# Dynamic convolution, instance normalisation and 8x8 frequency-domain patch attention with residuals

A Trainium2 kernel in raw Bass, and a series of changes to it. Each change is traced through the code, then its result is given.

The first phase goes through the images in pairs: it forms instance statistics, softmax attention weights and a sigmoid gate, runs a 3x3 dynamic convolution from `x3`, adds it to `xq`, and stores the sum to `x2_d` and an fp16 high and low split of its normalised form to `xn_d`. The second phase goes through half images: it builds 10x10 windows around 8x8 patches, multiplies the patches' spectra, transforms back, normalises, gates with a depthwise convolution and adds the residual from `x2_d`. Both phases share one SBUF `arena`, so the second reuses the words of the first, and eight PSUM banks change roles between them. Each engine has its own instruction stream, and only semaphores order the streams, many of them with thresholds that grow with the image or unit number. DMA completions add 16 and compute instructions add 1.

## The inputs

The reference program's inputs, by name, type and shape:

~~~text
x: float32 [16, 32, 128, 128]
L0_conv_att_w1: float32 [17, 32]
L0_conv_bn_gamma: float32 [17]
L0_conv_bn_beta: float32 [17]
L0_conv_att_w2: float32 [4, 17]
L0_conv_weight: float32 [4, 32, 1, 3, 3]
L0_conv_conv1_w: float32 [32, 32]
L0_conv_conv1_b: float32 [32]
L1_conv_w_hidden: float32 [192, 32]
L1_conv_w_dw: float32 [192, 1, 3, 3]
L1_conv_norm_w: float32 [64]
L1_conv_norm_b: float32 [64]
L1_conv_w_out: float32 [32, 64]
~~~

## The kernel

This version passes the check below.

~~~python
from contextlib import ExitStack
import numpy as np
import concourse.bass as bass
from concourse import mybir
EPS = 1e-5
TEMPERATURE = 30.0
X_SCALE = 256.0
TINY = 1e-30
def constants():
    p = np.arange(128)
    same_channel = (p[:, None] % 32 == p[None, :] % 32).astype(np.float32)
    out = {"identity": np.eye(128, dtype=np.float32), "quarter_mean": same_channel / 4,
           "image_mean": same_channel / (4 * 4096)}
    group = np.zeros((128, 32), np.float32)
    for g in range(3):
        group[32 * g:32 * g + 32, g] = 1
    out["tap_group"] = group
    support = np.zeros((32, 130, 128), np.float32)
    support[0, 1:129, 1:] = 1
    support[1, 1:129, :] = 1
    support[2, 1:129, :127] = 1
    support[3] = 1
    out["support"] = support.reshape(32, 130 * 128)
    u, v = np.meshgrid(np.arange(8), np.arange(8), indexing="ij")
    u, v = u.ravel(), v.ravel()
    spectra = np.zeros((9, 3, 64, 10, 10), np.float64)
    for dy in range(3):
        for dx in range(3):
            for y in range(8):
                for x in range(8):
                    a = 2 * np.pi * ((u * y + v * x) % 8) / 8
                    spectra[3 * dy + dx, :, :, y + dy, x + dx] = [np.cos(a), np.sin(a), np.cos(a) + np.sin(a)]
    out["spectra"] = spectra.reshape(9, 192 * 100).astype(np.float32)
    a = 2 * np.pi * ((u[:, None] * u[None, :] + v[:, None] * v[None, :]) % 8) / 8
    out["inverse"] = (np.concatenate([np.cos(a) + np.sin(a), np.sin(a) - np.cos(a)]) / 64).astype(np.float32)
    return out
def build(nc, t, out):
    f32, f16 = mybir.dt.float32, mybir.dt.float16
    ALU, ACT, X_AXIS = mybir.AluOpType, mybir.ActivationFunctionType, mybir.AxisListType.X
    x = t["x"]
    NB, C, H, W = x.shape
    PIX = H * W
    Q = 4
    QPIX = PIX // Q
    NCH = QPIX // 512
    WP = W + 2
    HALF = H // 2 + 2
    WIN = 100
    LAST = 2 * NB - 1
    def dram(name, shape, dt):
        return nc.dram_tensor(name, shape, dt, kind="Internal").ap()
    x2_d = dram("x2_d", [NB, C, PIX], f32)
    xn_d = dram("xn_d", [NB, 2, C, H + 2, WP], f16)
    ctx = ExitStack()
    with ctx:
        def sb(name, cols, dt=f32, rows=128):
            return ctx.enter_context(nc.sbuf_tensor(name, [rows, cols], dt))[:, :]
        banks = [ctx.enter_context(nc.psum_tensor(f"bank{i}", [128, 512], f32))[:, :] for i in range(8)]
        sems = {}
        def sem(name):
            if name not in sems:
                sems[name] = ctx.enter_context(nc.semaphore(name))
            return sems[name]
        def need(eng, name, value):
            if not isinstance(value, int) or value > 0:
                eng.wait_ge(sem(name), value)
        def at(ap, offset, *dims):
            return bass.AP(tensor=ap.tensor, offset=ap.offset + offset, ap=[ap.ap[0]] + [list(d) for d in dims])
        WORDS = 53200
        arena = sb("arena", WORDS)
        top = [0]
        def take(cols, dt=f32):
            words = cols if dt == f32 else (cols + 1) // 2
            a = arena[:, top[0]:top[0] + words]
            top[0] += words
            assert top[0] <= WORDS, top[0]
            return a if dt == f32 else a.bitcast(dt)
        small = {n: take(t[n].shape[1]) for n in ("identity", "inverse", "w_out")}
        ident = small["identity"]
        hidden_w = take(128, f16)
        v_w = take(9 * 64, f16)
        powers = take(16)
        tiny = {n: take(c) for n, c in (("v_scale", 1), ("v_shift", 1), ("sums", 16), ("neg_mu", 16),
                                        ("sq_sums", 16), ("var_eps", 16), ("rstd", 16))}
        phases = top[0]
        x3 = [take((H + 2) * W) for _ in range(2)]
        xq = [take(QPIX) for _ in range(2)]
        xnf = take(QPIX)
        xh, xl = take(QPIX // W * WP, f16), take(QPIX // W * WP, f16)
        prep_qk, prep_v = xnf[:, 0:128], xnf[:, 128:128 + 9 * 128]
        small |= {n: take(t[n].shape[1]) for n in
                  ("quarter_mean", "image_mean", "tap_group", "w1", "w2", "dyn_w", "conv1", "bias_row", "gamma", "beta",
                   "hidden_qk", "dw_qk", "hidden_v", "dw_v", "norm_w", "norm_b")}
        quarter_mean, image_mean = small["quarter_mean"], small["image_mean"]
        ones_row = take(128)
        conv_w = [take(96) for s in range(2)]
        mean_w = take(32)
        st1, st2 = take(6 * NCH), take(6 * NCH)
        tiny |= {n: take(c) for n, c in (
            ("mv1", 2), ("mean1", 1), ("dev1", 1), ("varq1", 1), ("ve1", 1), ("rstd1", 1), ("shift1", 1),
            ("mv2", 2), ("mean2", 1), ("dev2", 1), ("varq2", 1), ("ve2", 1), ("rstd2", 1), ("scale2", 1), ("shift2", 1),
            ("xnsum", 1), ("pooled", 1), ("hid", 1), ("hid_relu", 1), ("neg_max", 1), ("neg_max_t", 1), ("exps", 4),
            ("exp_sum", 1), ("exp_inv", 1), ("att", 4), ("att_all", 4), ("gate_exp", 1), ("gate_den", 1), ("gate", 1),
            ("chan_scale", 1), ("agg", 3), ("gammas", 1), ("qk_max", 1), ("qk_inv", 1), ("qk_back", 1),
            ("v_max", 1), ("v_inv", 1), ("d_max", 1), ("d_inv", 1), ("v_back", 1), ("dw_qk_s", 9), ("dw_v_n", 9))}
        phase_a_end = top[0]
        top[0] = phases
        hwin = take(128 * 128)
        Y = take(64 * 64)
        spec = arena[:, phases:phases + 192 * WIN]
        G = take(128 * 128)
        xs = [take(HALF * WP, f16) for _ in range(2)]
        q_sb = [take(512) for _ in range(2)]
        squares = arena[:, top[0] - 1024:top[0]]
        prod = [take(512) for _ in range(2)]
        gated = [take(512) for _ in range(2)]
        res = take(2048)
        win_at = top[0]
        win = [take(1632, f16) for _ in range(2)]
        dw_t = arena[:, max(win_at, phase_a_end):max(win_at, phase_a_end) + 128]
        assert max(win_at, phase_a_end) + 128 <= win_at + 800
        block = ctx.enter_context(nc.Block())
        def batch(pair, odd):
            return 2 * pair + odd, pair, odd
        @block.sync
        def _(sp):
            for name in small:
                rows = t[name].shape[0]
                sp.dma_start(small[name][0:rows, :], t[name]).then_inc(sem("small_in"), 16)
            def load_x3(b, n, s):
                flat = x[b].rearrange("c h w -> c (h w)")
                sp.dma_start(x3[s][0:32, W + 1:W + PIX], flat[:, 0:PIX - 1]).then_inc(sem(f"x3_in{s}"), 16)
                sp.dma_start(x3[s][32:64, W:W + PIX], flat).then_inc(sem(f"x3_in{s}"), 16)
                sp.dma_start(x3[s][64:96, W:W + PIX - 1], flat[:, 1:PIX]).then_inc(sem(f"x3_in{s}"), 16)
            def load_xq(b, n, s):
                flat = x[b].rearrange("c h w -> c (h w)")
                for q in range(Q):
                    sp.dma_start(xq[s][32 * q:32 * q + 32, :], flat[:, q * QPIX:(q + 1) * QPIX]).then_inc(sem(f"xq_in{s}"), 16)
            def store_a(b, n, s, more):
                need(sp, "x2_ready", NCH * (b + 1))
                for q in range(Q):
                    sp.dma_start(x2_d[b, :, q * QPIX:(q + 1) * QPIX], xq[s][32 * q:32 * q + 32, :]).then_inc(sem(f"x2_out{s}"), 16)
                if more is not None:
                    load_x3(*more)
                need(sp, "xl_ready", b + 1)
                for part, buf in ((0, xh), (1, xl)):
                    for q in range(Q):
                        sp.dma_start(xn_d[b, part, :, 1 + q * (H // Q):1 + (q + 1) * (H // Q), :].rearrange("c h w -> c (h w)"),
                                     buf[32 * q:32 * q + 32, :]).then_inc(sem("xn_out"), 16)
                if more is not None:
                    need(sp, f"x2_out{s}", 64 * (n + 1))
                    load_xq(*more)
            for s in range(2):
                load_xq(*batch(0, s))
                need(sp, "x3_zero", 2)
                load_x3(*batch(0, s))
                sp.dma_start(x3[s][96:128, :], t["support"]).then_inc(sem("support_in"), 16)
            images = xn_d.rearrange("b g c h w -> (b g c) h w").rearrange("(p e) h w -> p e h w", p=128)
            need(sp, "pads_zero", 2)
            for row in (0, H + 1):
                sp.dma_start(images[:, :, row, :], xh[:, 0:NB // 2 * WP].rearrange("p (e w) -> p e w", w=WP)).then_inc(sem("rows_out"), 16)
            with sp.Fori(0, NB // 2 - 1) as pair:
                for s in range(2):
                    store_a(*batch(pair, s), batch(pair + 1, s))
            for s in range(2):
                store_a(*batch(NB // 2 - 1, s), None)
            need(sp, "x2_out0", 64 * NB // 2)
            need(sp, "x2_out1", 64 * NB // 2)
            need(sp, "xn_out", 128 * NB)
            need(sp, "rows_out", 32)
            need(sp, "xl_ready", NB)
            sp.dma_start(spec[0:9, :], t["spectra"]).then_inc(sem("spectra_in"), 16)
            def load_xs(b, half):
                for g in range(4):
                    src = xn_d[b, g % 2, :, half * (H // 2):half * (H // 2) + HALF, :].rearrange("c h w -> c (h w)")
                    sp.dma_start(xs[half][32 * g:32 * g + 32, :], src).then_inc(sem(f"xs_in{half}"), 16)
            def image_rows(base, b, half, jr, s):
                first = (half * 8 + 2 * s + jr) * 8 * W
                return base[b, :, half * (PIX // 2):(half + 1) * (PIX // 2)].rearrange(
                    "c (l r) -> c l r", l=2)[:, :, first - half * (PIX // 2):first - half * (PIX // 2) + 8 * W]
            def load_res(b, half):
                for jr in range(2):
                    for s in range(2):
                        p0 = 64 * jr + 32 * s
                        sp.dma_start(res[p0:p0 + 32, :].rearrange("p (l r) -> p l r", l=2),
                                     image_rows(x2_d, b, half, jr, s)).then_inc(sem("res_in"), 16)
            def store_res(b, half):
                for jr in range(2):
                    for s in range(2):
                        p0 = 64 * jr + 32 * s
                        sp.dma_start(image_rows(out.rearrange("b c h w -> b c (h w)"), b, half, jr, s),
                                     res[p0:p0 + 32, :].rearrange("p (l r) -> p l r", l=2)).then_inc(sem("out_stored"), 16)
            load_xs(0, 0)
            load_xs(0, 1)
            load_res(0, 0)
            def unit_dma(u, prev, here, nxt):
                need(sp, "v_mm", 8 * u)
                if nxt is not None:
                    load_xs(*nxt)
                need(sp, "res_done", 4 * u)
                store_res(*prev)
                need(sp, "out_stored", 64 * u)
                if here is not None:
                    load_res(*here)
            with sp.Fori(0, NB - 1) as b:
                unit_dma(2 * b + 1, (b, 0), (b, 1), (b + 1, 0))
                unit_dma(2 * b + 2, (b, 1), (b + 1, 0), (b + 1, 1))
            unit_dma(LAST, (NB - 1, 0), (NB - 1, 1), None)
            unit_dma(LAST + 1, (NB - 1, 1), None, None)
            need(sp, "out_stored", 64 * 2 * NB)
        @block.gpsimd
        def _(pool):
            for s in range(2):
                pool.memset(x3[s][0:96, :], 0.0).then_inc(sem("x3_zero"), 1)
            pool.memset(xh.bitcast(f32), 0.0).then_inc(sem("pads_zero"), 1)
            pool.memset(xl.bitcast(f32), 0.0).then_inc(sem("pads_zero"), 1)
            pool.memset(powers, -0.5).then_inc(sem("pool_consts"), 1)
            pool.memset(ones_row, 1.0).then_inc(sem("pool_consts"), 1)
            need(pool, "pool_consts", 2)
            def root(b, k):
                need(pool, f"ve{k}", b + 1)
                pool.tensor_tensor(tiny[f"rstd{k}"], tiny[f"ve{k}"], powers[:, 0:1], ALU.pow).then_inc(sem(f"rstd{k}"), 1)
                need(pool, f"rstd{k}", b + 1)
            root(0, 1)
            root(1, 1)
            with pool.Fori(0, NB // 2 - 1) as pair:
                root(2 * pair, 2)
                root(2 * pair + 2, 1)
                root(2 * pair + 1, 2)
                root(2 * pair + 3, 1)
            root(NB - 2, 2)
            root(NB - 1, 2)
            need(pool, "xl_ready", NB)
            for s in range(2):
                pool.memset(win[s][:, 16 * WIN:1632].bitcast(f32), 0.0).then_inc(sem("win_room"), 1)
            need(pool, "win_room", 2)
            def roots(u):
                for k in range(4):
                    need(pool, "var_eps", 4 * u + k + 1)
                    pool.tensor_tensor(tiny["rstd"], tiny["var_eps"], powers, ALU.pow).then_inc(sem("root"), 1)
                    need(pool, "root", 4 * u + k + 1)
            with pool.Fori(0, 2 * NB) as u:
                roots(u)
        @block.tensor
        def _(pe):
            stats_bank, corr_bank = banks[4], banks[5]
            need(pe, "small_in", 16 * len(small))
            need(pe, "pool_consts", 2)
            need(pe, "prep_qk", 1)
            pe.transpose(banks[6][:, 0:128], prep_qk, ident)
            pe.transpose(banks[6][0:9, 128:256], tiny["dw_qk_s"], ident).then_inc(sem("qk_t"), 1)
            need(pe, "prep_v", 1)
            for tap in range(9):
                dst = banks[7][:, 64 * tap:64 * tap + 64] if tap < 8 else banks[0][:, 0:64]
                last = pe.transpose(dst, prep_v[0:64, 128 * tap:128 * tap + 128], ident[0:64, 0:64])
            last.then_inc(sem("v_t"), 1)
            need(pe, "low_parts", 1)
            def moments(b, k):
                need(pe, f"mv{k}", b + 1)
                pe.matmul(stats_bank[:, 0:1], quarter_mean, tiny[f"mv{k}"][:, 0:1], start=True, stop=True).then_inc(sem(f"mean_mm{k}"), 1)
                need(pe, f"varq{k}", b + 1)
                pe.matmul(stats_bank[:, 1:2], quarter_mean, tiny[f"varq{k}"], start=True, stop=True).then_inc(sem(f"var_mm{k}"), 1)
            def weights(b, n, s):
                moments(b, 1)
                need(pe, "xnsum", b + 1)
                pe.matmul(stats_bank[:, 2:3], image_mean, tiny["xnsum"], start=True, stop=True).then_inc(sem("pooled_mm"), 1)
                need(pe, "pooled", b + 1)
                pe.matmul(stats_bank[:, 3:4], small["w1"], tiny["pooled"], start=True, stop=True).then_inc(sem("hid_mm"), 1)
                need(pe, "hid_relu", b + 1)
                pe.matmul(stats_bank[0:1, 4:8], tiny["hid_relu"], small["w2"], start=True, stop=True).then_inc(sem("logit_mm"), 1)
                need(pe, "att", b + 1)
                pe.matmul(stats_bank[:, 8:12], ones_row[0:1, :], tiny["att"][0:1, :], start=True, stop=True).then_inc(sem("att_mm"), 1)
                need(pe, "mean_w", b + 1)
                pe.matmul(corr_bank[96:128, 0:96], mean_w[0:96, :], conv_w[s][0:96, :], start=True, stop=False)
                pe.matmul(corr_bank[96:128, 0:96], ident[0:96, 0:32], small["bias_row"][0:96, :], start=False, stop=True).then_inc(sem("corr_mm"), 1)
            def conv(b, n, s):
                need(pe, "conv_w", b + 1)
                need(pe, "edges", 2 * (b + 1))
                need(pe, "support_in", 32)
                for k in range(NCH):
                    need(pe, "x2_ready", NCH * b + k - 3)
                    for q in range(Q):
                        for dy in range(3):
                            row = q * (H // Q) + 4 * k + dy
                            mm = pe.matmul(banks[k % 4][32 * q:32 * q + 32, :], conv_w[s][:, 32 * dy:32 * dy + 32],
                                           x3[s][:, row * W:row * W + 512], start=dy == 0, stop=dy == 2)
                    mm.then_inc(sem("conv_mm"), 1)
            def slot(b, n, s, after):
                moments(b - 1, 2)
                conv(b, n, s)
                if after is not None:
                    weights(*after)
            weights(*batch(0, 0))
            conv(*batch(0, 0))
            weights(*batch(0, 1))
            with pe.Fori(0, NB // 2 - 1) as pair:
                slot(*batch(pair, 1), batch(pair + 1, 0))
                slot(*batch(pair + 1, 0), batch(pair + 1, 1))
            slot(*batch(NB // 2 - 1, 1), None)
            moments(NB - 1, 2)
            need(pe, "spectra_in", 16)
            for m0 in range(0, 192, 8):
                need(pe, "g_ready", m0 // 8 - 3)
                for m in range(m0, m0 + 8):
                    chans = dw_t[0:9, 64:128] if m < 128 else dw_t[0:9, 0:64]
                    mm = pe.matmul(banks[m0 // 8 % 4][0:WIN, 64 * (m - m0):64 * (m - m0) + 64],
                                   spec[0:9, WIN * m:WIN * m + WIN], chans, start=True, stop=True)
                mm.then_inc(sem("g_mm"), 1)
            need(pe, "g_ready", 24)
            t_bank, f_bank, i_bank = banks[4], banks[6], banks[7]
            v_banks = [banks[5], banks[7]]
            def hidden_group(u, g):
                if g % 4 == 0:
                    need(pe, "win_ready", 8 * u + g // 4 + 1)
                if g < 4:
                    need(pe, "q_copied", 16 * u)
                    need(pe, "prod_ready", 16 * u)
                need(pe, "h_ready", 32 * u + g - 3)
                w = win[g // 4 % 2]
                for i in range(4):
                    first = (4 * (g % 4) + i) * WIN
                    mm = pe.matmul(banks[g % 4][:, 128 * i:128 * i + 128], w[:, first:first + 128], hidden_w,
                                   start=True, stop=True)
                mm.then_inc(sem("hidden_mm"), 1)
            def v_chunk(u, half, k, jr, between):
                need(pe, "gated", 8 * u + max(2 * k + jr - 1, 0))
                if k == 0:
                    need(pe, "y_ready", 8 * (u + 1))
                for s in range(2):
                    for tap in range(9):
                        dy, dx = tap // 3, tap % 3
                        row = 8 * (2 * s + jr) + dy
                        mm = pe.matmul(v_banks[jr][64 * s:64 * s + 64, :], v_w[:, 64 * tap:64 * tap + 64],
                                       at(xs[half], row * WP + 32 * k + dx, [32 * WP, 2], [WP, 8], [1, 32]),
                                       start=tap == 0, stop=tap == 8)
                        if (9 * s + tap) % 4 == 3:
                            between()
                mm.then_inc(sem("v_mm"), 1)
            def turn(u, k, jr):
                need(pe, "y_norm", 4 * u + k + 1)
                need(pe, "t_copied", 8 * u + 2 * k + jr)
                for i in range(4):
                    tr = pe.transpose(t_bank[:, 128 * i:128 * i + 128],
                                      at(Y, 8 * k + 4 * jr + i, [32, 128]), ident)
                tr.then_inc(sem("turned"), 1)
            def project(u, k):
                need(pe, "res_done", 4 * u + k)
                for jr in range(2):
                    need(pe, "gated", 8 * u + 2 * k + jr + 1)
                    mm = pe.matmul(f_bank[64 * jr:64 * jr + 64, :], small["w_out"], gated[jr], start=True, stop=True)
                mm.then_inc(sem("project_mm"), 1)
            def front(u, half, tail):
                groups = iter(range(32 if u is not None else 0))
                def between():
                    g = next(groups, None)
                    if g is not None:
                        hidden_group(u, g)
                for k in range(4):
                    if tail is None:
                        for _ in range(8):
                            between()
                        continue
                    for jr in range(2):
                        v_chunk(tail, 1 - half, k, jr, between)
                    if k > 0:
                        project(tail, k - 1)
                    for jr in range(2):
                        turn(tail, k, jr)
            def spectral(u, tail):
                def inverse(n):
                    need(pe, "prod_ready", 16 * u + n + 1)
                    if n % 2 == 0:
                        need(pe, "y_ready", 8 * u + n // 2)
                    if n == 0 and tail is not None:
                        need(pe, "gated", 8 * u)
                    for lam in range(2):
                        mm = pe.matmul(i_bank[64 * lam:64 * lam + 64, 256 * (n % 2):256 * (n % 2) + 256], small["inverse"],
                                       at(prod[n % 2], 64 * lam, [128, 4], [1, 64]), start=True, stop=True)
                    mm.then_inc(sem("inverse_mm"), 1)
                need(pe, "h_ready", 32 * (u + 1))
                for n in range(16):
                    for name, first, bank, free in (("q_mm", 0, banks[n % 2], "q_copied"), ("k_mm", 64, banks[2 + n % 2], "prod_ready")):
                        need(pe, free, 16 * u + n - 1)
                        for i in range(4):
                            ch = first + 4 * n + i
                            mm = pe.matmul(bank[:, 128 * i:128 * i + 128], G[0:WIN, 128 * ch:128 * ch + 128],
                                           hwin[0:WIN, 128 * ch:128 * ch + 128], start=True, stop=True)
                        mm.then_inc(sem(name), 1)
                    if n == 1 and tail is not None:
                        project(tail, 3)
                    if n > 0:
                        inverse(n - 1)
                inverse(15)
            front(0, 0, None)
            spectral(0, None)
            with pe.Fori(0, NB - 1) as b:
                for half in (1, 0):
                    u = 2 * b + 2 - half
                    front(u, half, u - 1)
                    spectral(u, u - 1)
            front(LAST, 1, LAST - 1)
            spectral(LAST, LAST - 1)
            front(None, 0, LAST)
            project(LAST, 3)
        @block.scalar
        def _(act):
            def copy(dst, src, name):
                act.activation(dst, src, ACT.Copy).then_inc(sem(name), 1)
            need(act, "qk_t", 1)
            copy(hidden_w, banks[6][:, 0:128], "hidden_hi")
            copy(dw_t[0:9, :], banks[6][0:9, 128:256], "dw_t")
            need(act, "v_t", 1)
            act.activation(v_w[:, 0:512], banks[7], ACT.Copy)
            copy(v_w[:, 512:576], banks[0][:, 0:64], "v_hi")
            def weights(b, n, s):
                need(act, "shift1", b + 1)
                need(act, f"xq_in{s}", 64 * (n + 1))
                act.activation(xnf, xq[s], ACT.Identity, bias=tiny["shift1"], scale=tiny["rstd1"],
                               accum_out=tiny["xnsum"]).then_inc(sem("xnsum"), 1)
                need(act, "pooled", b + 1)
                act.activation(tiny["gate_exp"], tiny["pooled"], ACT.Exp, scale=-1.0).then_inc(sem("gate_exp"), 1)
                need(act, "neg_max_t", b + 1)
                act.activation(tiny["exps"][0:1, :], stats_psum[0:1, 4:8], ACT.Exp, scale=1.0 / TEMPERATURE,
                               bias=tiny["neg_max_t"][0:1, :], accum_out=tiny["exp_sum"][0:1, :]).then_inc(sem("exps"), 1)
            def normalise(b, n, s):
                need(act, "shift2", b + 1)
                need(act, "xn_out", 128 * b)
                rows = lambda a: a.rearrange("p (h w) -> p h w", w=W)
                padded = xh.rearrange("p (h w) -> p h w", w=WP)[:, :, 1:W + 1]
                act.activation(padded, rows(xq[s]), ACT.Identity, bias=tiny["shift2"], scale=tiny["scale2"]).then_inc(sem("xh_ready"), 1)
                need(act, "xnsum", b + 2 if not (isinstance(b, int) and b >= NB - 1) else NB)
                act.activation(xnf, xq[s], ACT.Identity, bias=tiny["shift2"], scale=tiny["scale2"]).then_inc(sem("xnf_ready"), 1)
            stats_psum = banks[4]
            weights(*batch(0, 0))
            need(act, "rows_out", 32)
            weights(*batch(0, 1))
            with act.Fori(0, NB // 2 - 1) as pair:
                for s in range(2):
                    normalise(*batch(pair, s))
                    weights(*batch(pair + 1, s))
            normalise(*batch(NB // 2 - 1, 0))
            normalise(*batch(NB // 2 - 1, 1))
            g_rows = G.rearrange("p (c m) -> p c m", m=128)
            for i in range(24):
                need(act, "g_mm", i + 1)
                src = banks[i % 4][0:WIN, :].rearrange("p (m c) -> p c m", m=8)
                if i < 16:
                    act.activation(g_rows[0:WIN, 64:128, 8 * i:8 * i + 8], src, ACT.Copy).then_inc(sem("g_ready"), 1)
                else:
                    act.activation(g_rows[0:WIN, 0:64, 8 * i - 128:8 * i - 120], src, ACT.Copy)
                    act.activation(g_rows[0:WIN, 0:64, 8 * i - 64:8 * i - 56], src, ACT.Copy).then_inc(sem("g_ready"), 1)
            h_rows = hwin.rearrange("p (c j) -> p c j", j=128)
            Y_out = Y.rearrange("p (s c j) -> p c s j", s=2, j=32)
            Y_sq = Y.rearrange("p (s c j) -> p s c j", s=2, j=32)
            def windows_out(u, g):
                pr, k = g // 4, g % 4
                first = 64 * (pr // 4) + 32 * (pr // 2 % 2) + 8 * k + 4 * (pr % 2)
                need(act, "hidden_mm", 32 * u + g + 1)
                act.activation(h_rows[0:WIN, :, first:first + 4],
                               banks[g % 4][0:WIN, :].rearrange("p (i c) -> p c i", i=4), ACT.Copy).then_inc(sem("h_ready"), 1)
            def square(u, k):
                need(act, "y_centred", 4 * u + k + 1)
                if k > 0:
                    need(act, "sq_sums", 4 * u + k)
                act.activation(squares.rearrange("p (s c j) -> p s c j", s=2, j=8), Y_sq[:, :, :, 8 * k:8 * k + 8],
                               ACT.Square).then_inc(sem("squared"), 1)
            def turned_out(u, k, jr):
                need(act, "turned", 8 * u + 2 * k + jr + 1)
                need(act, "project_mm", 4 * u + k)
                for lam in range(2):
                    ins = act.activation(at(gated[jr], 256 * lam, [32, 8], [8, 4], [1, 8]),
                                         at(banks[4], 64 * lam, [8, 8], [128, 4], [1, 8]), ACT.Identity,
                                         bias=tiny["v_shift"], scale=tiny["v_scale"])
                ins.then_inc(sem("t_copied"), 1)
            def front(u, tail):
                groups = iter(range(32 if u is not None else 0))
                def some(n):
                    for _ in range(n):
                        g = next(groups, None)
                        if g is not None:
                            windows_out(u, g)
                for k in range(4):
                    if tail is None:
                        some(8)
                        continue
                    some(3)
                    if k == 0:
                        square(tail, 0)
                    some(3)
                    if k < 3:
                        square(tail, k + 1)
                    some(2)
                    for jr in range(2):
                        turned_out(tail, k, jr)
            def spectral(u):
                for n in range(16):
                    need(act, "q_mm", 16 * u + n + 1)
                    need(act, "prod_ready", 16 * u + n - 1)
                    copy(q_sb[n % 2], banks[n % 2], "q_copied")
                    if n % 2 == 1 and n >= 3:
                        inverse_out(u, n // 2 - 1)
                inverse_out(u, 7)
            def inverse_out(u, e):
                need(act, "inverse_mm", 16 * u + 2 * e + 2)
                act.activation(Y_out[:, 8 * e:8 * e + 8, :, :], banks[7].rearrange("p (c s j) -> p c s j", s=2, j=32),
                               ACT.Copy).then_inc(sem("y_ready"), 1)
            front(0, None)
            spectral(0)
            with act.Fori(0, NB - 1) as b:
                for half in (1, 0):
                    u = 2 * b + 2 - half
                    front(u, u - 1)
                    spectral(u)
            front(LAST, LAST - 1)
            spectral(LAST)
            front(None, LAST)
        @block.vector
        def _(dve):
            def step(ins, name):
                ins.then_inc(sem(name), 1)
            def link(ins, name, value):
                ins.then_inc(sem(name), 1)
                dve.wait_ge(sem(name), value)
            T = tiny
            need(dve, "small_in", 16 * len(small))
            need(dve, "pads_zero", 2)
            link(dve.tensor_scalar(T["gammas"], small["gamma"], float(1 / np.sqrt(np.float32(1 + EPS))), None, ALU.mult), "prep", 1)
            link(dve.tensor_reduce(T["qk_max"], small["hidden_qk"], X_AXIS, ALU.max, apply_absolute_value=True), "prep", 2)
            link(dve.tensor_scalar(T["qk_max"], T["qk_max"], TINY, None, ALU.max), "prep", 3)
            link(dve.reciprocal(T["qk_inv"], T["qk_max"]), "prep", 4)
            link(dve.tensor_scalar(T["qk_back"], T["qk_max"], 1 / X_SCALE, None, ALU.mult), "prep", 5)
            for g in range(4):
                link(dve.tensor_scalar(prep_qk[:, 32 * g:32 * g + 32], small["hidden_qk"], T["qk_inv"], None, ALU.mult), "prep", 6 + g)
            link(dve.tensor_scalar(T["dw_qk_s"], small["dw_qk"], T["qk_back"], None, ALU.mult), "prep_qk", 1)
            link(dve.tensor_reduce(T["v_max"], small["hidden_v"], X_AXIS, ALU.max, apply_absolute_value=True), "prep", 10)
            link(dve.tensor_scalar(T["v_max"], T["v_max"], TINY, None, ALU.max), "prep", 11)
            link(dve.reciprocal(T["v_inv"], T["v_max"]), "prep", 12)
            link(dve.tensor_reduce(T["d_max"], small["dw_v"], X_AXIS, ALU.max, apply_absolute_value=True), "prep", 13)
            link(dve.tensor_scalar(T["d_max"], T["d_max"], TINY, None, ALU.max), "prep", 14)
            link(dve.reciprocal(T["d_inv"], T["d_max"]), "prep", 15)
            link(dve.tensor_scalar(T["dw_v_n"], small["dw_v"], T["d_inv"], None, ALU.mult), "prep", 16)
            for tap in range(9):
                for g in range(4):
                    ins = dve.tensor_scalar(prep_v[:, 128 * tap + 32 * g:128 * tap + 32 * g + 32], small["hidden_v"],
                                            T["v_inv"], T["dw_v_n"][:, tap:tap + 1], ALU.mult, ALU.mult)
            step(ins, "prep_v")
            link(dve.tensor_scalar(T["v_back"], T["v_max"], T["d_max"], 1 / X_SCALE, ALU.mult, ALU.mult), "prep", 17)
            dve.tensor_scalar(T["v_scale"], small["norm_w"], T["v_back"], None, ALU.mult)
            step(dve.tensor_scalar(T["v_shift"], small["norm_b"], T["v_back"], None, ALU.mult), "v_consts")
            need(dve, "hidden_hi", 1)
            dve.tensor_tensor(hidden_w[64:128, :], banks[6][64:128, 0:128], hidden_w[64:128, :], ALU.subtract)
            need(dve, "v_hi", 1)
            dve.tensor_tensor(v_w[64:128, 0:512], banks[7][64:128, :], v_w[64:128, 0:512], ALU.subtract)
            step(dve.tensor_tensor(v_w[64:128, 512:576], banks[0][64:128, 0:64], v_w[64:128, 512:576], ALU.subtract), "low_parts")
            stats_bank, corr_bank = banks[4], banks[5]
            def moments(b, k, stats):
                need(dve, f"st{k}", NCH * (b + 1))
                dve.memset(T[f"dev{k}"], 0.0)
                link(dve.bn_aggr(T[f"mv{k}"], stats), f"mv{k}", b + 1)
                need(dve, f"mean_mm{k}", b + 1)
                dve.tensor_copy(T[f"mean{k}"], stats_bank[:, 0:1])
                link(dve.tensor_tensor(T[f"dev{k}"], T[f"mv{k}"][:, 0:1], stats_bank[:, 0:1], ALU.subtract), f"dev{k}", b + 1)
                link(dve.scalar_tensor_tensor(T[f"varq{k}"], T[f"dev{k}"], T[f"dev{k}"], T[f"mv{k}"][:, 1:2], ALU.mult, ALU.add), f"varq{k}", b + 1)
                need(dve, f"var_mm{k}", b + 1)
                link(dve.tensor_scalar(T[f"ve{k}"], stats_bank[:, 1:2], EPS, None, ALU.add), f"ve{k}", b + 1)
                need(dve, f"rstd{k}", b + 1)
            def edges(b, n, s):
                need(dve, f"x3_in{s}", 48 * (n + 1))
                step(dve.memset(at(x3[s][0:32, :], W, [W, H]), 0.0), "edges")
                step(dve.memset(at(x3[s][64:96, :], 2 * W - 1, [W, H]), 0.0), "edges")
            def weights(b, n, s):
                need(dve, f"xq_in{s}", 64 * (n + 1))
                for k in range(NCH):
                    step(dve.bn_stats(st1[:, 6 * k:6 * k + 6], xq[s][:, 512 * k:512 * k + 512]), "st1")
                moments(b, 1, st1)
                link(dve.scalar_tensor_tensor(T["shift1"], T["mean1"], -1.0, T["rstd1"], ALU.mult, ALU.mult), "shift1", b + 1)
                need(dve, "pooled_mm", b + 1)
                step(dve.tensor_copy(T["pooled"], stats_bank[:, 2:3]), "pooled")
                need(dve, "hid_mm", b + 1)
                link(dve.tensor_scalar(T["hid"], stats_bank[:, 3:4], T["gammas"], small["beta"], ALU.mult, ALU.add), "hid", b + 1)
                step(dve.tensor_scalar(T["hid_relu"], T["hid"], 0.0, None, ALU.max), "hid_relu")
                need(dve, "logit_mm", b + 1)
                link(dve.tensor_reduce(T["neg_max"][0:1, :], stats_bank[0:1, 4:8], X_AXIS, ALU.max, negate=True), "neg_max", b + 1)
                step(dve.tensor_scalar(T["neg_max_t"][0:1, :], T["neg_max"][0:1, :], 1.0 / TEMPERATURE, None, ALU.mult), "neg_max_t")
                need(dve, "gate_exp", b + 1)
                link(dve.tensor_scalar(T["gate_den"], T["gate_exp"], 1.0, None, ALU.add), "gate_den", b + 1)
                link(dve.reciprocal(T["gate"], T["gate_den"]), "gate", b + 1)
                step(dve.tensor_scalar(T["chan_scale"], T["gate"], T["rstd1"], None, ALU.mult), "chan_scale")
                need(dve, "exps", b + 1)
                link(dve.reciprocal(T["exp_inv"][0:1, :], T["exp_sum"][0:1, :]), "exp_inv", b + 1)
                step(dve.tensor_scalar(T["att"][0:1, :], T["exps"][0:1, :], T["exp_inv"][0:1, :], None, ALU.mult), "att")
                need(dve, "att_mm", b + 1)
                link(dve.tensor_copy(T["att_all"], stats_bank[:, 8:12]), "att_all", b + 1)
                agg, dyn = T["agg"][0:96, :], small["dyn_w"][0:96, :]
                link(dve.tensor_scalar(agg, dyn[:, 0:3], T["att_all"][0:96, 0:1], None, ALU.mult), "agg", 4 * b + 1)
                for k in range(1, 4):
                    link(dve.scalar_tensor_tensor(agg, dyn[:, 3 * k:3 * k + 3], T["att_all"][0:96, k:k + 1], agg, ALU.mult, ALU.add), "agg", 4 * b + 1 + k)
                need(dve, "chan_scale", b + 1)
                for dy in range(3):
                    dve.tensor_scalar(conv_w[s][0:96, 32 * dy:32 * dy + 32], small["conv1"][0:96, :], agg[:, dy:dy + 1],
                                      T["chan_scale"][0:96, :], ALU.mult, ALU.mult)
                step(dve.tensor_scalar(mean_w, small["tap_group"], T["mean1"], -1.0, ALU.mult, ALU.mult), "mean_w")
                need(dve, "corr_mm", b + 1)
                step(dve.tensor_copy(conv_w[s][96:128, :], corr_bank[96:128, 0:96]), "conv_w")
                edges(b, n, s)
            def conv(b, n, s):
                for k in range(NCH):
                    need(dve, "conv_mm", NCH * b + k + 1)
                    piece = xq[s][:, 512 * k:512 * k + 512]
                    step(dve.tensor_tensor(piece, banks[k % 4], piece, ALU.add), "x2_ready")
                    if k > 0:
                        second_stats(b, s, k - 1)
                second_stats(b, s, NCH - 1)
            def second_stats(b, s, k):
                need(dve, "x2_ready", NCH * b + k + 1)
                step(dve.bn_stats(st2[:, 6 * k:6 * k + 6], xq[s][:, 512 * k:512 * k + 512]), "st2")
            def normalise(b, n, s):
                moments(b, 2, st2)
                link(dve.tensor_scalar(T["scale2"], T["rstd2"], X_SCALE, None, ALU.mult), "scale2", b + 1)
                step(dve.scalar_tensor_tensor(T["shift2"], T["mean2"], -1.0, T["scale2"], ALU.mult, ALU.mult), "shift2")
            def low(b):
                need(dve, "xnf_ready", b + 1)
                padded = lambda a: a.rearrange("p (h w) -> p h w", w=WP)[:, :, 1:W + 1]
                step(dve.tensor_tensor(padded(xl), xnf.rearrange("p (h w) -> p h w", w=W), padded(xh), ALU.subtract), "xl_ready")
            weights(*batch(0, 0))
            conv(*batch(0, 0))
            weights(*batch(0, 1))
            with dve.Fori(0, NB // 2 - 1) as pair:
                for prev, here, after in ((batch(pair, 0), batch(pair, 1), batch(pair + 1, 0)),
                                          (batch(pair, 1), batch(pair + 1, 0), batch(pair + 1, 1))):
                    normalise(*prev)
                    low(prev[0])
                    conv(*here)
                    weights(*after)
            normalise(*batch(NB // 2 - 1, 0))
            low(NB - 2)
            conv(*batch(NB // 2 - 1, 1))
            normalise(*batch(NB // 2 - 1, 1))
            low(NB - 1)
            Y4 = Y.rearrange("p (s c j) -> p s c j", s=2, j=32)
            sq4 = squares.rearrange("p (s c j) -> p s c j", s=2, j=8)
            by_chan = lambda a: a.rearrange("p s c j -> p s j c")
            over = lambda a: a.rearrange("p (s j) -> p s j", s=2).unsqueeze(2).broadcast_to([128, 2, 64, 8])
            def window(u, half, r, b=None):
                need(dve, "hidden_mm", 32 * u + 4 * (r - 1))
                if r == 0:
                    need(dve, f"xs_in{half}", 64 * (b + 1))
                step(dve.tensor_copy(win[r % 2][:, 0:16 * WIN].rearrange("p (j y x) -> p j y x", y=10, x=10),
                                     at(xs[half], 8 * r * WP, [8, 16], [WP, 10], [1, 10])), "win_ready")
            def centre(u, k):
                if k == 0:
                    need(dve, "y_ready", 8 * (u + 1))
                piece = Y4[:, :, :, 8 * k:8 * k + 8]
                link(dve.tensor_reduce(T["sums"].rearrange("p (s j) -> p s j", s=2), by_chan(piece), X_AXIS, ALU.add), "sums", 4 * u + k + 1)
                link(dve.tensor_scalar(T["neg_mu"], T["sums"], -1.0 / 64, None, ALU.mult), "neg_mu", 4 * u + k + 1)
                step(dve.tensor_tensor(piece, piece, over(T["neg_mu"]), ALU.add), "y_centred")
            def variance(u, k):
                need(dve, "squared", 4 * u + k + 1)
                link(dve.tensor_reduce(T["sq_sums"].rearrange("p (s j) -> p s j", s=2), by_chan(sq4), X_AXIS, ALU.add), "sq_sums", 4 * u + k + 1)
                need(dve, "root", 4 * u + k)
                step(dve.tensor_scalar(T["var_eps"], T["sq_sums"], 1.0 / 64, EPS, ALU.mult, ALU.add), "var_eps")
            def scale(u, k):
                piece = Y4[:, :, :, 8 * k:8 * k + 8]
                need(dve, "root", 4 * u + k + 1)
                need(dve, "y_centred", 4 * u + k + 1)
                step(dve.tensor_tensor(piece, piece, over(T["rstd"]), ALU.mult), "y_norm")
            def gate(u, k, jr):
                need(dve, "t_copied", 8 * u + 2 * k + jr + 1)
                need(dve, "v_mm", 8 * u + 2 * k + jr + 1)
                step(dve.tensor_tensor(gated[jr], gated[jr], [banks[5], banks[7]][jr], ALU.mult), "gated")
            def residual(u, k):
                need(dve, "project_mm", 4 * u + k + 1)
                if k == 0:
                    need(dve, "res_in", 64 * (u + 1))
                piece = at(res, 32 * k, [1024, 2], [W, 8], [1, 32])
                step(dve.tensor_tensor(piece, banks[6].rearrange("p (l r w) -> p l r w", l=2, r=8), piece, ALU.add), "res_done")
            def front(u, half, tail):
                rows = iter(range(2, 8)) if u is not None else iter(())
                def windows(n):
                    for _ in range(n):
                        r = next(rows, None)
                        if r is not None:
                            window(u, half, r)
                if tail is None:
                    windows(6)
                    return
                centre(tail, 0)
                centre(tail, 1)
                variance(tail, 0)
                windows(1)
                scale(tail, 0)
                windows(1)
                for k in range(4):
                    if k + 2 < 4:
                        centre(tail, k + 2)
                    if k + 1 < 4:
                        variance(tail, k + 1)
                    windows(min(k, 1))
                    if k + 1 < 4:
                        scale(tail, k + 1)
                    windows(min(k, 1))
                    for jr in range(2):
                        gate(tail, k, jr)
                    if k > 0:
                        residual(tail, k - 1)
            def spectral(u, tail, nxt):
                for n in range(16):
                    need(dve, "q_copied", 16 * u + n + 1)
                    need(dve, "k_mm", 16 * u + n + 1)
                    need(dve, "inverse_mm", 16 * u + n - 1)
                    step(dve.tensor_tensor(prod[n % 2], banks[2 + n % 2], q_sb[n % 2], ALU.mult), "prod_ready")
                    if n == 1 and tail is not None:
                        residual(tail, 3)
                    if nxt is not None and n in (8, 10):
                        window(nxt[0], nxt[1], (n - 8) // 2, nxt[2])
            need(dve, "g_ready", 24)
            need(dve, "win_room", 2)
            window(0, 0, 0, 0)
            window(0, 0, 1, 0)
            front(0, 0, None)
            spectral(0, None, (1, 1, 0))
            with dve.Fori(0, NB - 1) as b:
                for half in (1, 0):
                    u = 2 * b + 2 - half
                    front(u, half, u - 1)
                    spectral(u, u - 1, (u + 1, 1 - half, b + 1))
            front(LAST, 1, LAST - 1)
            spectral(LAST, LAST - 1, None)
            front(None, 0, LAST)
            residual(LAST, 3)
def kernel(**inputs):
    import concourse.bacc as bacc
    from concourse.bass_utils import run_bass_kernel_spmd
    a = {n: np.asarray(v) for n, v in inputs.items()}
    def padded(v, rows):
        return np.pad(v, ((0, rows - v.shape[0]), (0, 0)))
    def column(v):
        return v.reshape(-1, 1)
    hidden, dw = a["L1_conv_w_hidden"], a["L1_conv_w_dw"].reshape(192, 9)
    w_out = a["L1_conv_w_out"].T
    zero = np.zeros_like(w_out)
    dyn = a["L0_conv_weight"].reshape(4, 32, 3, 3)
    bias_row = np.zeros((96, 96), np.float32)
    bias_row[3, 32:64] = a["L0_conv_conv1_b"]
    arrays = {
        "x": a["x"],
        "w1": np.pad(a["L0_conv_att_w1"].T, ((0, 96), (0, 111))),
        "w2": padded(a["L0_conv_att_w2"].T, 128),
        "dyn_w": dyn.transpose(3, 1, 0, 2).reshape(96, 12),
        "conv1": np.tile(a["L0_conv_conv1_w"].T, (3, 1)),
        "bias_row": bias_row,
        "gamma": padded(column(a["L0_conv_bn_gamma"]), 128),
        "beta": padded(column(a["L0_conv_bn_beta"]), 128),
        "hidden_qk": hidden[0:128], "dw_qk": dw[0:128],
        "hidden_v": np.tile(hidden[128:], (2, 1)), "dw_v": np.tile(dw[128:], (2, 1)),
        "norm_w": np.tile(column(a["L1_conv_norm_w"]), (2, 1)), "norm_b": np.tile(column(a["L1_conv_norm_b"]), (2, 1)),
        "w_out": np.block([[w_out, zero], [zero, w_out]]),
        **constants(),
    }
    arrays = {n: np.ascontiguousarray(v) for n, v in arrays.items()}
    nc = bacc.Bacc("TRN2", target_bir_lowering=False, num_devices=1)
    t = {n: nc.dram_tensor(f"{n}_in", v.shape, mybir.dt.from_np(v.dtype), kind="ExternalInput").ap() for n, v in arrays.items()}
    out = nc.dram_tensor("out", a["x"].shape, mybir.dt.float32, kind="ExternalOutput").ap()
    build(nc, t, out)
    r = run_bass_kernel_spmd(nc, [{f"{n}_in": v for n, v in arrays.items()}], core_ids=[0])
    return r.results[0]["out"]
~~~

## The check

Each version is built for the chip and then run in the instruction-level simulator with its race detector on. The run must end, and the outputs must be finite and agree with the reference within bounds. A version can fail by a data race (a PSUM bank conflict among them), a semaphore race, a deadlock, NaN or inf, wrong values, a read of memory that it has not written, or a refusal by the build. The simulator fills memory that was never written with NaN and refuses most reads of bytes that still belong to an earlier tile.

## Change 1, to the kernel above

~~~diff
--- before.py
+++ after.py
@@ -158,7 +158,7 @@
             images = xn_d.rearrange("b g c h w -> (b g c) h w").rearrange("(p e) h w -> p e h w", p=128)
             need(sp, "pads_zero", 2)
             for row in (0, H + 1):
-                sp.dma_start(images[:, :, row, :], xh[:, 0:NB // 2 * WP].rearrange("p (e w) -> p e w", w=WP)).then_inc(sem("rows_out"), 16)
+                sp.dma_start(images[:, :, row, :], xh[:, 0:NB // 2 * WP].rearrange("p (e w) -> p e w", w=WP)).then_inc(sem("xn_out"), 16)
             with sp.Fori(0, NB // 2 - 1) as pair:
                 for s in range(2):
                     store_a(*batch(pair, s), batch(pair + 1, s))
@@ -166,8 +166,7 @@
                 store_a(*batch(NB // 2 - 1, s), None)
             need(sp, "x2_out0", 64 * NB // 2)
             need(sp, "x2_out1", 64 * NB // 2)
-            need(sp, "xn_out", 128 * NB)
-            need(sp, "rows_out", 32)
+            need(sp, "xn_out", 128 * NB + 32)
             need(sp, "xl_ready", NB)
             sp.dma_start(spec[0:9, :], t["spectra"]).then_inc(sem("spectra_in"), 16)
             def load_xs(b, half):
@@ -323,7 +322,8 @@
                                    start=True, stop=True)
                 mm.then_inc(sem("hidden_mm"), 1)
             def v_chunk(u, half, k, jr, between):
-                need(pe, "gated", 8 * u + max(2 * k + jr - 1, 0))
+                if k > 0:
+                    need(pe, "gated", 8 * u + 2 * k + jr - 1)
                 if k == 0:
                     need(pe, "y_ready", 8 * (u + 1))
                 for s in range(2):
@@ -338,13 +338,15 @@
                 mm.then_inc(sem("v_mm"), 1)
             def turn(u, k, jr):
                 need(pe, "y_norm", 4 * u + k + 1)
-                need(pe, "t_copied", 8 * u + 2 * k + jr)
+                if k + jr > 0:
+                    need(pe, "t_copied", 8 * u + 2 * k + jr)
                 for i in range(4):
                     tr = pe.transpose(t_bank[:, 128 * i:128 * i + 128],
                                       at(Y, 8 * k + 4 * jr + i, [32, 128]), ident)
                 tr.then_inc(sem("turned"), 1)
             def project(u, k):
-                need(pe, "res_done", 4 * u + k)
+                if k > 0:
+                    need(pe, "res_done", 4 * u + k)
                 for jr in range(2):
                     need(pe, "gated", 8 * u + 2 * k + jr + 1)
                     mm = pe.matmul(f_bank[64 * jr:64 * jr + 64, :], small["w_out"], gated[jr], start=True, stop=True)
@@ -432,7 +434,7 @@
                 act.activation(xnf, xq[s], ACT.Identity, bias=tiny["shift2"], scale=tiny["scale2"]).then_inc(sem("xnf_ready"), 1)
             stats_psum = banks[4]
             weights(*batch(0, 0))
-            need(act, "rows_out", 32)
+            need(act, "xn_out", 32)
             weights(*batch(0, 1))
             with act.Fori(0, NB // 2 - 1) as pair:
                 for s in range(2):
@@ -466,7 +468,8 @@
                                ACT.Square).then_inc(sem("squared"), 1)
             def turned_out(u, k, jr):
                 need(act, "turned", 8 * u + 2 * k + jr + 1)
-                need(act, "project_mm", 4 * u + k)
+                if k > 0:
+                    need(act, "project_mm", 4 * u + k)
                 for lam in range(2):
                     ins = act.activation(at(gated[jr], 256 * lam, [32, 8], [8, 4], [1, 8]),
                                          at(banks[4], 64 * lam, [8, 8], [128, 4], [1, 8]), ACT.Identity,
@@ -657,7 +660,8 @@
             def variance(u, k):
                 need(dve, "squared", 4 * u + k + 1)
                 link(dve.tensor_reduce(T["sq_sums"].rearrange("p (s j) -> p s j", s=2), by_chan(sq4), X_AXIS, ALU.add), "sq_sums", 4 * u + k + 1)
-                need(dve, "root", 4 * u + k)
+                if k > 0:
+                    need(dve, "root", 4 * u + k)
                 step(dve.tensor_scalar(T["var_eps"], T["sq_sums"], 1.0 / 64, EPS, ALU.mult, ALU.add), "var_eps")
             def scale(u, k):
                 piece = Y4[:, :, :, 8 * k:8 * k + 8]
~~~

The change counts the pad-row stores on `xn_out` instead of `rows_out`, adjusts two waits to that, and skips several waits at the first step of a unit. Two things are to be checked: whether `xn_out` at `128 * b` in `normalise` proves every earlier store from `xh` landed, and whether other waits order what the skipped `gated`, `t_copied`, `res_done`, `project_mm` and `root` waits ordered.

The two pad-row stores add 2 × 16 = 32 to `xn_out`, and `store_a` adds 8 × 16 = 128 per image, half from `xh` and half from `xl`. In the last `normalise`, b is NB - 1: the pad rows and images 0 to NB - 2 bring 128·(NB - 1) + 32, while the scalar engine awaits `128 * b`, which is 32 short.

Each store has 32 rows and runs on 16 engines, which the Trainium skill's DMA page lets finish independently, each adding 1. Four engines that owe all eight stores of image NB - 2 leave exactly 32 missing. For that image `more` is `None`, so no awaited load stands behind its stores either. Different sets of stores can meet the wait, and the activation into `padded` may overwrite `xh` under a pending store.

The skipped waits are covered: `inverse(0)` awaited `gated` at `8 * u`, for which `gate` had awaited `t_copied`; `turned` follows the last `project` in matmul order; `scale` awaited `root`; `residual` precedes `gate` in VectorE's queue. The fault is the `xn_out` threshold.

Verdict: it fails with a semaphore race.

Result: the version failed with a semaphore race.

~~~text
SemaphoreRace: Activation (I-4164) waits for semaphore $108 xn_out >= 1920, which can be met by SP (I-307) (incremented it to 1840), SP (I-308) (incremented it to 1856), SP (I-309) (incremented it to 1872), SP (I-310) (incremented it to 1888), SP (I-311) (incremented it to 1904), SP (I-312) (incremented it to 1920) and also by SP (I-309) (incremented it to 1872), SP (I-310) (incremented it to 1888), SP (I-311) (incremented it to 1904), SP (I-312) (incremented it to 1920), SP (I-313) (incremented it to 1936), SP (I-314) (incremented it to 1952): on hardware the wait may pass after either.
~~~

## Change 2, to the kernel above

~~~diff
--- before.py
+++ after.py
@@ -265,9 +265,9 @@
                 need(pe, "xnsum", b + 1)
                 pe.matmul(stats_bank[:, 2:3], image_mean, tiny["xnsum"], start=True, stop=True).then_inc(sem("pooled_mm"), 1)
                 need(pe, "pooled", b + 1)
-                pe.matmul(stats_bank[:, 3:4], small["w1"], tiny["pooled"], start=True, stop=True).then_inc(sem("hid_mm"), 1)
+                pe.matmul(stats_bank[0:17, 3:4], small["w1"], tiny["pooled"], start=True, stop=True).then_inc(sem("hid_mm"), 1)
                 need(pe, "hid_relu", b + 1)
-                pe.matmul(stats_bank[0:1, 4:8], tiny["hid_relu"], small["w2"], start=True, stop=True).then_inc(sem("logit_mm"), 1)
+                pe.matmul(stats_bank[0:1, 4:8], tiny["hid_relu"][0:17, :], small["w2"][0:17, :], start=True, stop=True).then_inc(sem("logit_mm"), 1)
                 need(pe, "att", b + 1)
                 pe.matmul(stats_bank[:, 8:12], ones_row[0:1, :], tiny["att"][0:1, :], start=True, stop=True).then_inc(sem("att_mm"), 1)
                 need(pe, "mean_w", b + 1)
@@ -572,13 +572,14 @@
                 need(dve, f"xq_in{s}", 64 * (n + 1))
                 for k in range(NCH):
                     step(dve.bn_stats(st1[:, 6 * k:6 * k + 6], xq[s][:, 512 * k:512 * k + 512]), "st1")
+                need(dve, "st1", NCH * (b + 1))
                 moments(b, 1, st1)
                 link(dve.scalar_tensor_tensor(T["shift1"], T["mean1"], -1.0, T["rstd1"], ALU.mult, ALU.mult), "shift1", b + 1)
                 need(dve, "pooled_mm", b + 1)
                 step(dve.tensor_copy(T["pooled"], stats_bank[:, 2:3]), "pooled")
                 need(dve, "hid_mm", b + 1)
-                link(dve.tensor_scalar(T["hid"], stats_bank[:, 3:4], T["gammas"], small["beta"], ALU.mult, ALU.add), "hid", b + 1)
-                step(dve.tensor_scalar(T["hid_relu"], T["hid"], 0.0, None, ALU.max), "hid_relu")
+                link(dve.tensor_scalar(T["hid"][0:17, :], stats_bank[0:17, 3:4], T["gammas"][0:17, :], small["beta"][0:17, :], ALU.mult, ALU.add), "hid", b + 1)
+                step(dve.tensor_scalar(T["hid_relu"][0:17, :], T["hid"][0:17, :], 0.0, None, ALU.max), "hid_relu")
                 need(dve, "logit_mm", b + 1)
                 link(dve.tensor_reduce(T["neg_max"][0:1, :], stats_bank[0:1, 4:8], X_AXIS, ALU.max, negate=True), "neg_max", b + 1)
                 step(dve.tensor_scalar(T["neg_max_t"][0:1, :], T["neg_max"][0:1, :], 1.0 / TEMPERATURE, None, ALU.mult), "neg_max_t")
@@ -615,6 +616,7 @@
                 need(dve, "x2_ready", NCH * b + k + 1)
                 step(dve.bn_stats(st2[:, 6 * k:6 * k + 6], xq[s][:, 512 * k:512 * k + 512]), "st2")
             def normalise(b, n, s):
+                need(dve, "st2", NCH * (b + 1))
                 moments(b, 2, st2)
                 link(dve.tensor_scalar(T["scale2"], T["rstd2"], X_SCALE, None, ALU.mult), "scale2", b + 1)
                 step(dve.scalar_tensor_tensor(T["shift2"], T["mean2"], -1.0, T["scale2"], ALU.mult, ALU.mult), "shift2")
@@ -744,8 +746,8 @@
     bias_row[3, 32:64] = a["L0_conv_conv1_b"]
     arrays = {
         "x": a["x"],
-        "w1": np.pad(a["L0_conv_att_w1"].T, ((0, 96), (0, 111))),
-        "w2": padded(a["L0_conv_att_w2"].T, 128),
+        "w1": padded(a["L0_conv_att_w1"].T, 128),
+        "w2": a["L0_conv_att_w2"].T,
         "dyn_w": dyn.transpose(3, 1, 0, 2).reshape(96, 12),
         "conv1": np.tile(a["L0_conv_conv1_w"].T, (3, 1)),
         "bias_row": bias_row,
~~~

The change narrows the attention's hidden layer to 17 rows, passes `w1` and `w2` without that padding, and adds waits on `st1` and `st2`. Two things are to be checked: whether all operands from `w1` through `hid_relu` to `w2` agree on 17 rows and read only written ones, and whether the shifted arena keeps `dw_t` clear of buffers live with it.

The old padding `((0, 96), (0, 111))` made `w1` 128 × 128, so its unpadded form is 32 × 17 and `padded(..., 128)` gives 128 × 17. As the stationary operand it yields 17 output partitions, which is `stats_bank[0:17, 3:4]`. `hid` and `hid_relu` are written on rows 0:17, from `gammas` and `beta` with 128 rows each. The next matmul contracts `tiny["hid_relu"][0:17, :]` with `small["w2"][0:17, :]`, and the load's `rows = t[name].shape[0]` is 17. Every row read is written, and the dropped rows had zero weight in `w2`.

`w1` now takes 17 words, so `phase_a_end` falls by 111 to `phases` + 50,782, while `win_at` stays at `phases` + 50,564. `dw_t` covers 50,782 to 50,910: above every first-phase buffer and below `win_at + 800`, which is 51,364. The gpsimd memset of `win[0]` starts at word 800, and `window(0, 0, 0, 0)` follows `need(dve, "g_ready", 24)`, when every matmul reading `dw_t` has completed. The added `st1` and `st2` waits repeat the counts in `moments`.

Verdict: it passes the check.

Result: the version passed the check.

## Change 3, to the kernel above

~~~diff
--- before.py
+++ after.py
@@ -158,7 +158,7 @@
             images = xn_d.rearrange("b g c h w -> (b g c) h w").rearrange("(p e) h w -> p e h w", p=128)
             need(sp, "pads_zero", 2)
             for row in (0, H + 1):
-                sp.dma_start(images[:, :, row, :], xh[:, 0:NB // 2 * WP].rearrange("p (e w) -> p e w", w=WP)).then_inc(sem("rows_out"), 16)
+                sp.dma_start(images[:, :, row, :], xh[:, 0:NB // 2 * WP].rearrange("p (e w) -> p e w", w=WP)).then_inc(sem("xn_out"), 16)
             with sp.Fori(0, NB // 2 - 1) as pair:
                 for s in range(2):
                     store_a(*batch(pair, s), batch(pair + 1, s))
@@ -344,7 +344,8 @@
                                       at(Y, 8 * k + 4 * jr + i, [32, 128]), ident)
                 tr.then_inc(sem("turned"), 1)
             def project(u, k):
-                need(pe, "res_done", 4 * u + k)
+                if k > 0:
+                    need(pe, "res_done", 4 * u + k)
                 for jr in range(2):
                     need(pe, "gated", 8 * u + 2 * k + jr + 1)
                     mm = pe.matmul(f_bank[64 * jr:64 * jr + 64, :], small["w_out"], gated[jr], start=True, stop=True)
@@ -432,7 +433,7 @@
                 act.activation(xnf, xq[s], ACT.Identity, bias=tiny["shift2"], scale=tiny["scale2"]).then_inc(sem("xnf_ready"), 1)
             stats_psum = banks[4]
             weights(*batch(0, 0))
-            need(act, "rows_out", 32)
+            need(act, "xn_out", 32)
             weights(*batch(0, 1))
             with act.Fori(0, NB // 2 - 1) as pair:
                 for s in range(2):
@@ -466,7 +467,8 @@
                                ACT.Square).then_inc(sem("squared"), 1)
             def turned_out(u, k, jr):
                 need(act, "turned", 8 * u + 2 * k + jr + 1)
-                need(act, "project_mm", 4 * u + k)
+                if k > 0:
+                    need(act, "project_mm", 4 * u + k)
                 for lam in range(2):
                     ins = act.activation(at(gated[jr], 256 * lam, [32, 8], [8, 4], [1, 8]),
                                          at(banks[4], 64 * lam, [8, 8], [128, 4], [1, 8]), ACT.Identity,
~~~

The change counts the pad-row stores on `xn_out`, has the scalar engine await 32 there, and skips the `res_done` and `project_mm` waits at `k == 0`. Two things are to be checked: whether the sync engine's wait for `rows_out` at 32 has increments that satisfy it, and whether `xn_out` at `128 * b` in `normalise` covers every earlier store from `xh`.

Both pad-row stores now increment `xn_out`, and no line of the changed kernel increments `rows_out`, yet the sync engine keeps `need(sp, "rows_out", 32)`. That wait can never be met, and the load of `spec` stands behind it. It is reached only after the last `store_a`, which awaits `xl_ready` at NB. `low(NB - 1)` supplies that after `xnf_ready` from the scalar engine's last `normalise`. The wait inside that `normalise` is therefore met first.

There b is NB - 1. The pad rows add 32 and images 0 to NB - 2 add 128 each, so 128·(NB - 1) + 32 increments are due, while `need(act, "xn_out", 128 * b)` asks for 32 fewer, two stores' worth. A store's 16 engines finish independently, and with `more` equal to `None` no later load that the scalar engine awaits follows image NB - 2's eight stores. Six stores' worth of increments from that image suffice, and different sets can supply them. The wait may pass while a store from `xh` is pending, and the activation into `padded` then overwrites its source.

Verdict: it fails with a semaphore race.

Result: the version failed with a semaphore race.

~~~text
SemaphoreRace: Activation (I-4177) waits for semaphore $108 xn_out >= 1920, which can be met by SP (I-307) (incremented it to 1840), SP (I-308) (incremented it to 1856), SP (I-309) (incremented it to 1872), SP (I-310) (incremented it to 1888), SP (I-311) (incremented it to 1904), SP (I-312) (incremented it to 1920) and also by SP (I-309) (incremented it to 1872), SP (I-310) (incremented it to 1888), SP (I-311) (incremented it to 1904), SP (I-312) (incremented it to 1920), SP (I-313) (incremented it to 1936), SP (I-314) (incremented it to 1952): on hardware the wait may pass after either.
~~~
